# Layer-1 message buffer and slot sums: two message buffers, one wide PE sum per chunk, slot partials folded in the node transpose

A Trainium2 kernel in raw Bass, reviewed for correctness before it was run.

## The reference

~~~python
import numpy as np
import jax
import jax.numpy as jnp
def _softmax(x, axis=-1):
    return jax.nn.softmax(x, axis=axis)
def _gelu(x):
    return jax.nn.gelu(x, approximate=True)
def _silu(x):
    return jax.nn.silu(x)
def _sigmoid(x):
    return jax.nn.sigmoid(x)
def _layernorm(x, axis=-1, eps=1e-05):
    m = jnp.mean(x, axis=axis, keepdims=True)
    v = jnp.var(x, axis=axis, keepdims=True)
    return (x - m) / jnp.sqrt(v + eps)
def _scatter_add(tgt, idx, src, axis=0):
    return tgt.at[idx].add(src)
def _segment_sum(src, seg, n):
    return jax.ops.segment_sum(src, seg, n)
kernel_name = 'mk_gnn_preln_d2_gnn_r8_08af9c'
def setup_inputs(seed: int=0):
    np.random.seed(seed)
    _w = jnp.asarray
    def _rec_inputs():
        import jax
        import jax.numpy as jnp
        _gk = jax.random.key(seed)
        x = -0.000202 + 1 * jax.random.normal(jax.random.fold_in(_gk, 1), (12500, 64), jnp.float32)
        _s = jax.random.randint(jax.random.fold_in(_gk, 2), (200000,), 0, 12500, jnp.int32)
        _d = jax.random.randint(jax.random.fold_in(_gk, 3), (200000,), 0, 12500, jnp.int32)
        _loop = jnp.arange(12500, dtype=jnp.int32)
        src = jnp.concatenate([_s, _d, _loop])
        dst = jnp.concatenate([_d, _s, _loop])
        _o = jnp.argsort(dst, stable=True)
        src = src[_o]
        dst = dst[_o]
        return (x, src, dst)
    x, src, dst = _rec_inputs()
    def _L0_gnn_setup():
        import jax, jax.numpy as jnp
        import numpy as np
        N_SRC = 12500
        N_EDGES = 125000
        IN_FEATS = 64
        N_CLASSES = 64
        key = jax.random.key(seed)
        k1, k2, k3, k4, k5 = jax.random.split(key, 5)
        x = jax.random.normal(k1, (N_SRC, IN_FEATS), dtype=jnp.float32)
        W_self = jax.random.normal(k2, (IN_FEATS, N_CLASSES), dtype=jnp.float32) / np.sqrt(IN_FEATS)
        W_neigh = jax.random.normal(k3, (IN_FEATS, N_CLASSES), dtype=jnp.float32) / np.sqrt(IN_FEATS)
        b = jnp.zeros((N_CLASSES,), dtype=jnp.float32)
        src = jax.random.randint(k4, (N_EDGES,), 0, N_SRC, dtype=jnp.int32)
        dst = jax.random.randint(k5, (N_EDGES,), 0, N_SRC, dtype=jnp.int32)
        return {'x': x, 'W_self': W_self, 'W_neigh': W_neigh, 'b': b, 'src': src, 'dst': dst, 'num_dst': N_SRC}
    _L0_gnn_all = _L0_gnn_setup()
    _L0_gnn_in = {k: v for k, v in _L0_gnn_all.items() if k in ('W_self', 'W_neigh', 'b')}
    del _L0_gnn_all
    def _L1_gnn_setup():
        import jax, jax.numpy as jnp
        import numpy as np
        N_NODES = 12500
        N_EDGES = 125000
        D = 64
        H = 128
        key = jax.random.key(seed)
        ks = jax.random.split(key, 12)
        x = jax.random.normal(ks[0], (N_NODES, D), dtype=jnp.float32)
        start = jax.random.randint(ks[1], (N_EDGES,), 0, N_NODES)
        end = jax.random.randint(ks[2], (N_EDGES,), 0, N_NODES)
        def w(k, fan_in, shape):
            return jax.random.normal(k, shape, dtype=jnp.float32) / jnp.sqrt(jnp.float32(fan_in))
        We1 = w(ks[3], 2 * D, (2 * D, H))
        be1 = jnp.zeros((H,), jnp.float32)
        We2 = w(ks[4], H, (H, 1))
        be2 = jnp.zeros((1,), jnp.float32)
        Wn1 = w(ks[5], 3 * D, (3 * D, H))
        bn1 = jnp.zeros((H,), jnp.float32)
        Wn2 = w(ks[6], H, (H, D))
        bn2 = jnp.zeros((D,), jnp.float32)
        return {'x': x, 'start': start, 'end': end, 'We1': We1, 'be1': be1, 'We2': We2, 'be2': be2, 'Wn1': Wn1, 'bn1': bn1, 'Wn2': Wn2, 'bn2': bn2}
    _L1_gnn_all = _L1_gnn_setup()
    _L1_gnn_in = {k: v for k, v in _L1_gnn_all.items() if k in ('We1', 'be1', 'We2', 'be2', 'Wn1', 'bn1', 'Wn2', 'bn2')}
    del _L1_gnn_all
    return {'x': x, 'src': src, 'dst': dst, 'L0_gnn_W_self': _L0_gnn_in['W_self'], 'L0_gnn_W_neigh': _L0_gnn_in['W_neigh'], 'L0_gnn_b': _L0_gnn_in['b'], 'L1_gnn_We1': _L1_gnn_in['We1'], 'L1_gnn_be1': _L1_gnn_in['be1'], 'L1_gnn_We2': _L1_gnn_in['We2'], 'L1_gnn_be2': _L1_gnn_in['be2'], 'L1_gnn_Wn1': _L1_gnn_in['Wn1'], 'L1_gnn_bn1': _L1_gnn_in['bn1'], 'L1_gnn_Wn2': _L1_gnn_in['Wn2'], 'L1_gnn_bn2': _L1_gnn_in['bn2']}
def reference(x, src, dst, L0_gnn_W_self, L0_gnn_W_neigh, L0_gnn_b, L1_gnn_We1, L1_gnn_be1, L1_gnn_We2, L1_gnn_be2, L1_gnn_Wn1, L1_gnn_bn1, L1_gnn_Wn2, L1_gnn_bn2):
    import jax
    import jax.numpy as jnp
    def _L0_gnn_ref(x, W_self, W_neigh, b, src, dst, num_dst):
        import jax, jax.numpy as jnp
        import numpy as np
        N_SRC = 12500
        N_EDGES = 125000
        IN_FEATS = 64
        N_CLASSES = 64
        msgs = x[src]
        summed = jax.ops.segment_sum(msgs, dst, num_segments=num_dst)
        deg = jax.ops.segment_sum(jnp.ones((src.shape[0],), x.dtype), dst, num_segments=num_dst)
        h_neigh = summed / jnp.maximum(deg, 1.0)[:, None]
        h_dst = x[:num_dst]
        h = h_dst @ W_self + h_neigh @ W_neigh + b
        return jax.nn.relu(h)
    def _L1_gnn_ref(x, start, end, We1, be1, We2, be2, Wn1, bn1, Wn2, bn2):
        import jax, jax.numpy as jnp
        import numpy as np
        N_NODES = 12500
        N_EDGES = 125000
        D = 64
        H = 128
        n = x.shape[0]
        xs = x[start]
        edge_inputs = jnp.concatenate([xs, x[end]], axis=1)
        h = jax.nn.relu(edge_inputs @ We1 + be1)
        e = jax.nn.sigmoid(h @ We2 + be2)
        m = e * xs
        m_sum = jax.ops.segment_sum(m, end, num_segments=n)
        m_max = jax.ops.segment_max(m, end, num_segments=n)
        m_max = jnp.where(jnp.isneginf(m_max), jnp.float32(0.0), m_max)
        messages = jnp.concatenate([m_max, m_sum], axis=-1)
        node_inputs = jnp.concatenate([messages, x], axis=1)
        h2 = jax.nn.relu(node_inputs @ Wn1 + bn1)
        x_out = h2 @ Wn2 + bn2 + x
        return x_out
    h = jnp.maximum(_layernorm(x, axis=-1), 0.0)
    x = x + _L0_gnn_ref(h, L0_gnn_W_self, L0_gnn_W_neigh, L0_gnn_b, src, dst, 12500)
    h = jnp.maximum(_layernorm(x, axis=-1), 0.0)
    x = x + _L1_gnn_ref(h, src, dst, L1_gnn_We1, L1_gnn_be1, L1_gnn_We2, L1_gnn_be2, L1_gnn_Wn1, L1_gnn_bn1, L1_gnn_Wn2, L1_gnn_bn2)
    return x
_drawn_inputs = setup_inputs
def setup_inputs(seed=0):
    import zlib
    import numpy as np
    out = dict(_drawn_inputs(seed))
    spreads = {'L0_gnn_b': (0.0, 0.1),
     'L1_gnn_be1': (0.0, 0.1),
     'L1_gnn_bn1': (0.0, 0.415),
     'L1_gnn_bn2': (0.0, 0.1)}
    factors = {}
    for name, (base, spread) in spreads.items():
        noise = np.random.default_rng([zlib.crc32(name.encode()), seed]).standard_normal(out[name].shape)
        drawn = base * np.exp(spread * noise) if base else spread * noise
        out[name] = jnp.asarray(drawn.astype(out[name].dtype))
    for name, factor in factors.items():
        out[name] = (out[name] * factor).astype(out[name].dtype)
    return out
~~~

## The kernel before

This version passed the check below.

Parts that the change does not touch are left out, as marked.

~~~python
from contextlib import ExitStack
import concourse.bass as bass
from concourse import mybir
F32 = mybir.dt.float32
BF16 = mybir.dt.bfloat16
I32 = mybir.dt.int32
ALU = mybir.AluOpType
ACT = mybir.ActivationFunctionType
AX = mybir.AxisListType
P = 128
EPS = 1e-5
SLOTS = 4
STAGES = 2
STAGE_COLS = 16
GROUP_COLS = STAGES * STAGE_COLS
PLACES = GROUP_COLS // SLOTS
STAGE_CHUNKS = STAGE_COLS // SLOTS
RUN = 64
BINS = 64
PARTS = 5
PCOLS = 2
EARLY = 12
READY = (16, 48, 80)
EPIECES = len(READY)
PIECE = EARLY // EPIECES
GROUP_PIECES = 6
WINDOW = 32
RROW = EARLY + RUN
FAR_KEY = float(1 << 20)
WORDS = 4
PIECES = 3
PAIRS = P // 2
SUBS = 4
SUB_PAIRS = PAIRS // SUBS
BANK_PAIRS = 4
PAIR_GROUPS = PAIRS // BANK_PAIRS
BANK = 512
XSEMS = 16
# ... lines 39 to 58 left out
def gnn_kernel(nc, x, src, dst, w_self, w_neigh, b0, we1, be1, we2, be2, wn1, bn1, wn2, bn2, out):
    N, D = x.shape
    E = src.shape[0]
    H = we1.shape[1]
    T = -(-N // P)
    NP = T * P
    NROWS = NP + P
    FULL = N // P
    REST = N - FULL * P
    TPAIRS = T // 2
    REC_PART = -(-T // 7)
    FIRST_E = READY[0] // 2
    GROUPS_E = -(-EPIECES * T // GROUP_PIECES)
    GROUPS_L0 = TPAIRS - FIRST_E
    GROUPS_OF = [s * T // GROUP_PIECES // 2 * 2 for s in range(EPIECES)] + [GROUPS_L0 - 1]
# ... lines 74 to 76 left out
    ROW = max(r for r in range(1, T * D // (PARTS * PCOLS) + 1) if E % r == 0)
    TOP = E // ROW
    PASS = PARTS * PCOLS
    SITER = -(-(T + 1) // PASS)
    SCOLS = SITER * PASS
    THALF = 7
    TITER = T // (2 * THALF)
    assert TITER * 2 * THALF == T and T <= P and THALF * (SLOTS + 1) >= GROUP_COLS
    SRC_ROWS = -(-(E + RUN) // RUN)
    SRC_PAD = SRC_ROWS * RUN - E
    MAXCOLS = E + T * (SLOTS + 1)
    ECHUNKS = EARLY // SLOTS
    MAXCHUNKS = MAXCOLS // SLOTS + T * (1 + ECHUNKS)
    MAXBLOCKS = E // RUN + T + 1
    STREAM = (MAXCOLS // RUN + 3 + THALF) * RUN
    def dram(name, shape, dt):
        return nc.dram_tensor(name, shape, dt).ap()
# ... lines 94 to 101 left out
    WROW = D + H
    OWN = WORDS + H + 2 * D
    B_AT, X_AT, H_AT = WORDS, WORDS + H, WORDS + H + D
    own_rows = dram("own_rows", (NP, OWN), F32)
    hA_table = dram("hA_table", (NROWS, WROW), F32)
    EROW = EARLY * WROW
    PROW = PIECE * WROW
    early_rows = dram("early_rows", (P, EPIECES * T * PROW), F32)
    with ExitStack() as ctx:
        def sb(name, shape, dt=F32):
            return ctx.enter_context(nc.sbuf_tensor(name, shape, dt))
        def psum(name, shape):
            return ctx.enter_context(nc.psum_tensor(name, shape, F32))
        def sem(name):
            return ctx.enter_context(nc.semaphore(name))
        ident = sb("ident", [P, P])
        ident_b = sb("ident_b", [P, P], BF16)
        upper = sb("upper", [P, P])
        next_p = sb("next_p", [P, P])
        first_p = sb("first_p", [P, P])
        ones = sb("ones", [P, P])
        w_cat = sb("w_cat", [2 * D, D])
        w_ab = sb("w_ab", [D + 1, 2 * H])
        w_n1a = sb("w_n1a", [2 * D, H])
        w_n1b = sb("w_n1b", [D, H])
        w_n2 = sb("w_n2", [H, D])
        b0_row = sb("b0_row", [1, D])
        bn2_row = sb("bn2_row", [1, D])
        bn1_col = sb("bn1_col", [H, 1])
        be2_col = sb("be2_col", [P, 1])
        eps_col = sb("eps_col", [P, 1])
        we2_rows = sb("we2_rows", [P, H])
        src_tail = sb("src_tail", [1, SRC_PAD], I32)
        zeros = sb("zeros", [P, WROW])
        zcols = sb("zcols", [P, RUN], I32)
        rec = sb("rec", [P, T, WORDS], I32)
# ... lines 138 to 148 left out
        HOT_LO, HOT_HI = 2 * SUB_PAIRS * P, 2 * SUB_PAIRS * 2 * T
# ... lines 150 to 211 left out
        one1 = sb("one1", [1, T])
        cat = sb("cat", [P, 2 * D])
        catT = sb("catT", [P, P])
        hT = sb("hT", [D + 1, P])
        h_tile = sb("h_tile", [P, D])
        h2T = sb("h2T", [H, P])
        stats = sb("stats", [P, 6])
        mv = sb("mv", [P, 2])
        std = sb("std", [P, 1])
        rstd = sb("rstd", [P, 1])
        pre = sb("pre", [P, SLOTS, H])
        act_w = sb("act_w", [P, SLOTS, H])
        z = sb("z", [P, SLOTS])
        msg = sb("msg", [P, SLOTS, D])
        run_max = sb("run_max", [P, SLOTS, D])
        win = sb("win", [P, 2, RUN], I32)
        src_lo = sb("src_lo", [P, 2 * RUN], I32)
        src_hi = sb("src_hi", [P, 2 * RUN], I32)
        idx_lo = sb("idx_lo", [P, 2 * RUN], BF16)
        idx_hi = sb("idx_hi", [P, 2 * RUN], BF16)
        iota_lo2 = sb("iota_lo2", [P, P, 2], BF16)
        iota_hi2 = sb("iota_hi2", [P, 2, T, 2], BF16)
        iota_p = sb("iota_p", [P, P], I32)
        xh = sb("xh", [P, 2, 3 * D])
        sum3 = sb("sum3", [P, D])
        normed = sb("normed", [P, D])
# ... lines 238 to 251 left out
        RING_END = (GROUP_COLS + SLOTS - 1) * WROW
# ... lines 253 to 425 left out
        TAB_DMAS = 16 * 3
        X_DMAS = 16 * 2
        W_DMAS = 16 * 14
# ... lines 429 to 431 left out
        def _(pool):
# ... lines 433 to 537 left out
            def gather_layer(ly, table, places):
                with in_one_block(pool, 0, groups(pool)) as g:
                    for h in range(STAGES):
                        wait_alone(pool, ly.staged[h], 16 * (g + 1))
                        for c in range(STAGE_CHUNKS * h, STAGE_CHUNKS * (h + 1)):
                            wait_alone(pool, ly.used, g * GROUP_COLS + (c + 1) * SLOTS)
                            for s in range(SLOTS):
                                col = (c * SLOTS + s) % STAGE_COLS
# ... lines 546 to 561 left out
        def _(sp):
# ... lines 563 to 570 left out
            EVEN = E // P * P
# ... lines 572 to 575 left out
            sp.dma_start(extra_rows.rearrange("(t p) d -> p t d", p=P),
                         zeros[:, 0:D].unsqueeze(1).to_broadcast([P, T, D])).then_inc(s_xzero, 16)
            sp.dma_start(ranked_rows.rearrange("(t p) w -> p t w", p=P),
                         zeros[:, 0:RROW].bitcast(I32).unsqueeze(1).to_broadcast([P, T, RROW])).then_inc(s_rzero, 16)
            sorted_by_tile = sorted_rows.rearrange("(t p) w -> p t w", p=P)
            with in_one_block(sp, 0, TITER) as it:
# ... lines 582 to 594 left out
            def load_late(it, h):
                sp.dma_start(runs[:, h, :, :], ranked_by_tile[:, bass.ds(it * (2 * THALF) + h * THALF, THALF), EARLY:RROW]
                             ).then_inc(s_late[h], 16)
            def write_tiles(it, h, more=True):
                _, before = tile_slots(sp, it * (2 * THALF) + h * THALF)
                wait_alone(sp, s_mask, it * (2 * THALF) + (h + 1) * THALF)
# ... lines 601 to 612 left out
            def store_early(j, e):
                wait_alone(sp, s_eg[e], j * (16 * PIECE) - (FIRST_E - 1) * (16 * PIECE))
                sp.dma_start(early_rows[:, bass.ds(j * (GROUP_PIECES * PROW) + (e - FIRST_E * GROUP_PIECES) * PROW, PROW)],
                             ebuf[:, e, :, :].rearrange("p k w -> p (k w)")).then_inc(s_ew[e], 16)
            def next_tiles(q, edges=True):
                wait_alone(sp, s_x1, q * 2 - 3)
                load_nodes(q * 2 - 2, 0)
# ... lines 620 to 693 left out
            def relay_layer(ly, mirror):
                n = groups(sp)
                with in_one_block(sp, 0, n) as g:
                    for h in range(STAGES):
                        for c in range(STAGE_CHUNKS * h, STAGE_CHUNKS * (h + 1)):
                            sp.wait_ge(ly.got[c], 16 * SLOTS * (g + 1))
                            if mirror and c == 0:
                                sp.dma_start(ring1[:, GROUP_COLS:GROUP_COLS + SLOTS - 1, :],
                                             ring1[:, 0:SLOTS - 1, :]).then_inc(s_mirror, 16)
                                sp.wait_ge(s_mirror, 16 * (g + 1))
                            sp.sem_inc(ly.landed, SLOTS)
                        next_cols = bass.ds(g * GROUP_COLS + GROUP_COLS + h * STAGE_COLS, STAGE_COLS)
                        sp.dma_start(stage[:, h, :], stream[:, next_cols]).then_inc(ly.staged[h], 16)
                for h in range(STAGES):
                    wait_alone(sp, ly.staged[h], 16 * (n + 1))
            for h in range(STAGES):
                sp.dma_start(stage[:, h, :], stream[:, h * STAGE_COLS:(h + 1) * STAGE_COLS]).then_inc(l1.staged[h], 16)
            relay_layer(l1, True)
        @block.vector
        def _(v):
            st = Steps(v, s_dve, wait_alone)
            def bc(t, n):
                return t.unsqueeze(2).to_broadcast([t.shape[0], t.shape[1], n])
            def bc_mid(t, n):
                return t.unsqueeze(1).to_broadcast([t.shape[0], n, t.shape[1]])
            v.memset(ones[:, :], 1.0).then_inc(s_zero, 1)
            st.done(v.memset(zeros[:, :], 0.0))
            st.done(v.memset(one1[:, :], 1.0))
            st.done(v.memset(src_tail[:, :], 0))
            st.done(v.memset(runs_m[:, :, :], 0))
            st.done(v.memset(zcols[:, :], 0))
            st.done(v.memset(eps_col[:, :], EPS))
            st.done(v.memset(iota_hi2[:, :, :, :], -1.0))
            st.done(v.memset(hT[D:D + 1, :], 1.0))
            st.link(v.memset(x_nodes[REST // 32 * 32:P, FULL, :], 0.0))
            v.memset(stats[:, :], 0.0).then_inc(s_zero, 1)
            v.wait_ge(s_const, 9)
            st.link(v.tensor_copy(q_node[:, :], q_i[:, :]))
            v.tensor_scalar(q_mid[:, :], q_node[:, :], -0.5, None, ALU.add).then_inc(s_q, 1)
            v.wait_ge(s_top, 16)
            v.tensor_copy(top[:, :], top_i[:, :]).then_inc(s_q, 1)
            st.done(v.tensor_copy(iota_bin[:, :], iota_i[:, 0:BINS]))
            st.done(v.tensor_copy(ident_b[:, :], ident[:, :]))
            st.done(v.tensor_copy(iota_lo2[:, :, :], bc(iota_p[:, :], 2)))
            for h in range(2):
                half = slice(h * (P // 2), (h + 1) * (P // 2))
                st.done(v.tensor_copy(iota_hi2[half, h, :, :], bc(iota_p[half, 1:T + 1], 2)))
            st.done(v.tensor_copy(iota_run[:, :], iota_i[:, :]))
            st.done(v.tensor_copy(tile_rank[:, :], tile_i[:, :]))
            def rows_of(at, after):
                v.wait_ge(s_bal, after)
                st.link(v.tensor_scalar(row[:, at], balance[:, at], 0.5, TOP / 2 - 1, ALU.mult, ALU.add))
                st.link_alone(v.tensor_scalar(row[:, at], row[:, at], 0.0, None, ALU.max))
            def stage_rows(at, a):
# ... lines 748 to 783 left out
            v.wait_ge(s_hd, 1)
            v.tensor_reduce(tile_deg[:, :], ps_t[0:T, 0:P], AX.X, ALU.max).then_inc(s_topmax, 1)
            v.wait_ge(s_hd, 2)
            st.link(v.tensor_copy(node_deg[:, :], ps_y[0:1, 0:T]))
# ... lines 788 to 790 left out
            v.tensor_scalar(thr[:, :], thr[:, :], (READY[0] + 1) * P - 0.5, None, ALU.add).then_inc(s_thr, 1)
            def layer_norm_relu(rows, to, scratch, n, count):
                st.link(v.tensor_reduce(cols[:, 0:n], rows, AX.X, ALU.add))
                st.link(v.tensor_scalar(cols[:, 0:n], cols[:, 0:n], 1.0 / D, None, ALU.mult))
                st.link(v.tensor_tensor(to, rows, bc(cols[:, 0:n], D), ALU.subtract))
                st.link(v.tensor_tensor(scratch, to, to, ALU.mult))
                v.tensor_reduce(cols2[:, 0:n], scratch, AX.X, ALU.add).then_inc(s_var, 1)
                v.wait_ge(s_std, count)
                st.link(v.reciprocal(cols3[:, 0:n], cols3[:, 0:n]))
# ... lines 800 to 822 left out
            def sort_tiles(tiles_at, next_at, h, count, tails):
# ... lines 824 to 828 left out
                v.scalar_tensor_tensor(out=rows_sb[:, tiles_at, WINDOW:RUN], in0=runs[:, h, :, WINDOW:RUN], scalar=float(P),
                                       in1=valid[:, :, WINDOW:RUN], op0=ALU.add, op1=ALU.mult).then_inc(s_srt, 1)
                wait_alone(v, s_srt, tails)
                if next_at is not None:
# ... lines 833 to 843 left out
            def stage_sorted(tiles_at, h, count):
                st.link(v.tensor_scalar(valid[:, :, :], valid[:, :, :], -1.0, None, ALU.mult))
                v.scalar_tensor_tensor(out=rows_sb[:, tiles_at, 0:WINDOW], in0=skey[:, :, :], scalar=-(FAR_KEY + P),
                                       in1=valid[:, :, 0:WINDOW], op0=ALU.add, op1=ALU.mult).then_inc(s_srt, 1)
                wait_alone(v, s_srt, count)
            SORT = 1 + 1 + 7 * (WINDOW // 8) + 7 * (WINDOW // 8 - 1) + 1
# ... lines 850 to 912 left out
            v.scalar_tensor_tensor(out=row_at[:, :, 0], in0=cols[:, :], scalar=float(RROW), in1=early_n[:, :],
                                   op0=ALU.mult, op1=ALU.add).then_inc(s_rec, 1)
            v.wait_ge(s_mxr, 1)
            st.link(v.tensor_scalar(over[:, :], over[:, :], float(1 - BINS), 0.0, ALU.add, ALU.max))
# ... lines 917 to 1031 left out
            def mean_of(q, c):
# ... lines 1033 to 1038 left out
                v.scalar_tensor_tensor(out=cat[:, D:2 * D], in0=sum3[:, :], scalar=rdeg[:, bass.ds(q * 2 + c, 1)],
                                       in1=xh[:, c, 2 * D:3 * D], op0=ALU.mult, op1=ALU.add).then_inc(s_cat, 1)
                v.tensor_copy(cat[:, 0:D], xh[:, c, D:2 * D]).then_inc(s_cat, 1)
            def new_x(q, c):
                if not isinstance(q, int) or q:
                    wait_alone(v, s_ownw[c], q * 16)
                wait_alone(v, s_y, q * 2 + (c + 1))
                v.scalar_tensor_tensor(out=node[:, c, X_AT:H_AT], in0=ps_new, scalar=0.0, in1=xh[:, c, 0:D],
                                       op0=ALU.max, op1=ALU.add).then_inc(s_x1, 1)
                wait_alone(v, s_x1, q * 2 + (c + 1))
                st.link_alone(v.bn_stats(stats[:, :], node[:, c, X_AT:H_AT]))
                v.bn_aggr(mv[:, :], stats[:, :]).then_inc(s_var1, 1)
            def new_h(q, c):
# ... lines 1052 to 1055 left out
                if not isinstance(q, int) or q:
                    wait_alone(v, s_hAw[c], q * 16)
                v.tensor_scalar(node[:, c, H_AT:OWN], normed[:, :], 0.0, None, ALU.max).then_inc(s_h1, 1)
                v.tensor_copy(node[:, c, 0:WORDS].bitcast(I32), at_tile(rec, q * 2 + c)).then_inc(s_h1, 1)
            def phase(q, c, new=True, ids=True, mean=True, last=True, late=None):
                if new:
                    hot_rows(q, c, 0)
# ... lines 1063 to 1089 left out
            PER_Q = 10
# ... lines 1091 to 1131 left out
            with v.If(highest_degree(v) > RUN):
                wait_alone(v, s_wr, 16 * (T // THALF))
                wait_alone(v, s_words, 16)
                with v.Fori(0, T) as i:
# ... lines 1136 to 1139 left out
                    with v.Fori(0, n) as b:
# ... lines 1141 to 1147 left out
                        gen.link(v.tensor_scalar(left, left, float(-RUN), None, ALU.add))
                        wait_alone(v, s_blkm, before + b + 1)
                        wait_alone(v, s_blkw, (before + b + 1) * 16)
                        v.nop()
            first = st.now()
            v.sem_inc(s_finished, 1)
            def own_at(i, lo, hi):
                return own[:, bass.ds(i & 3, 1), lo:hi]
            def late_rows(slot):
                return ring1[:, bass.ds(slot & (GROUP_COLS - 1), SLOTS), :]
            def early_rows_of(i, e):
                return early[:, bass.ds((i & 1) * EARLY + e * SLOTS, SLOTS), :]
            def pre_act(rows, i):
                v.tensor_tensor(pre[:, :, :], rows[:, :, D:WROW],
                                ps_b[:, bass.ds(i & 1, 1), :].to_broadcast([P, SLOTS, H]), ALU.add).then_inc(s_pre, 1)
            def weigh(w):
                v.wait_ge(s_pre, w + 1)
                v.scalar_tensor_tensor(out=act_w[:, :, :], in0=pre[:, :, :], scalar=0.0,
                                       in1=bc_mid(ps_we2, SLOTS), op0=ALU.max, op1=ALU.mult).then_inc(s_act, 1)
            def score(w):
                v.wait_ge(s_act, w + 1)
                v.tensor_reduce(z[:, :], act_w[:, :, :], AX.X, ALU.add).then_inc(s_z, 1)
            def message(w, rows):
                v.wait_ge(s_gate, w + 1)
                v.wait_ge(s_msgf, w + 1)
                v.tensor_tensor(msg[:, :, :], rows[:, :, 0:D], bc(gate[:, :], D), ALU.mult).then_inc(s_msg, 1)
            def maximum(w):
                v.wait_ge(s_msg, w + 1)
                v.wait_ge(s_acc, w + 1)
                return v.tensor_tensor(run_max[:, :, :], run_max[:, :, :], msg[:, :, :], ALU.max)
            def first_chunk(i, before):
                wait_alone(v, s_second, i + 2)
                wait_alone(v, s_el, i * 16 + 16)
                pre_act(early_rows_of(i, 0), i)
            def tile(i, before_it, next_it):
                slots, slots_before, n, before = walk.tile()
                def beside(w, rows, rows_before):
                    pre_act(rows, i)
                    message(w - 1, rows_before)
                    weigh(w)
                    maximum(w - 1).then_inc(s_acc, 1)
                    score(w)
                w = v.snap(before + 1)
                pre_act(early_rows_of(i, 1), i)
                message(before, early_rows_of(i, 0))
                weigh(w)
                v.wait_ge(s_msg, before + 1)
                v.wait_ge(s_acc, before + 1)
                v.tensor_copy(run_max[:, :, :], msg[:, :, :]).then_inc(s_acc, 1)
                score(w)
                for e in range(2, ECHUNKS):
                    w = v.snap(before + e)
                    beside(w, early_rows_of(i, e), early_rows_of(i, e - 1))
                w = v.snap(before + ECHUNKS)
                v.wait_ge(l1.landed, slots_before + SLOTS)
                beside(w, late_rows(slots_before), early_rows_of(i, ECHUNKS - 1))
                w = v.snap(before + ECHUNKS + 1)
                slot_1 = v.snap(slots_before + first_late(slots), min_val=1, max_val=MAXCOLS)
                v.wait_ge(l1.landed, slot_1 + SLOTS)
                beside(w, late_rows(slot_1), late_rows(slots_before))
                walk.go_on(slots, slots_before, n, before, next_it)
                with v.If(n > ECHUNKS + 2):
                    with v.Fori(ECHUNKS + 1, n - 1) as c:
                        w = v.snap(before + c + 1)
                        slot = v.snap(slot_1 + c * SLOTS - ECHUNKS * SLOTS)
                        v.wait_ge(l1.landed, slot + SLOTS)
                        beside(w, late_rows(slot), late_rows(slot - SLOTS))
                last = v.snap(before + n - 1)
                if next_it is not None:
                    first_chunk(next_it, last + 1)
                message(last, late_rows(slots_before + slots - SLOTS))
                if next_it is not None:
                    weigh(last + 1)
                maximum(last).then_inc(s_cmax, 1)
                if next_it is not None:
                    score(last + 1)
                if before_it is not None:
                    wait_alone(v, l1.catT, i)
                wait_alone(v, s_cmax, i + 1)
                v.tensor_reduce(cat[:, 0:D], run_max[:, :, :].rearrange("p s d -> p d s"), AX.X, ALU.max
                                ).then_inc(s_acc, 1)
            v.sem_inc(s_acc, 1)
            walk = Walk(v, "walk_v")
            first_chunk(0, 0)
            weigh(0)
            score(0)
            tile(0, None, 1)
            with in_one_block(v, 1, T - 1) as i:
                tile(i, i - 1, i + 1)
            def stage_out(tiles_at, h):
                v.tensor_copy(out_rows[:, h, :, :], out_ranked[:, tiles_at, :]).then_inc(s_outs, 1)
                v.tensor_copy(out_idx[:, h, :, :], ranked[:, tiles_at, 0:2]).then_inc(s_outs, 1)
            wait_alone(v, s_dve, st.now())
            wait_alone(v, s_finished, T - 1)
# ... lines 1242 to 1251 left out
        def _(act):
# ... lines 1253 to 1275 left out
            load(w_ab[D:D + 1, 0:H], zeros[0:1, 0:H])
            act.dma_start(h0_table[0:P, :], zeros[:, 0:D]).then_inc(s_h0w, 16)
            act.dma_start(hA_table[0:P, :], zeros[:, :]).then_inc(s_row, 16)
            h0_by_tile = h0_table[P:NROWS, :].rearrange("(t p) d -> p t d", p=P)
            with in_one_block(act, 0, 2 * TITER) as g:
# ... lines 1281 to 1288 left out
            def evict(q, c, g):
# ... lines 1290 to 1293 left out
                act.activation(counts[:, c, nodes, :].rearrange("p (b h) t -> p b (h t)", h=2),
                               ps_pairs[g & 1][:, :].rearrange("p (b w) -> p b w", b=BANK_PAIRS)[:, :, 0:2 * T],
                               ACT.Copy).then_inc(s_count, 1)
            def h1_copy(q, c):
                wait_alone(act, s_h1T, q * 2 + (c + 1))
                act.activation(hT[0:D, :], ps_T[0:D, :], ACT.Copy).then_inc(s_h1Ts, 1)
            def ab_copies(q, c):
                wait_alone(act, s_ab, q * 2 + (c + 1))
                act.activation(node[:, c, OWN:OWN + H], ps_ab[:, 0:H], ACT.Copy).then_inc(s_abs, 1)
                act.activation(node[:, c, B_AT:X_AT], ps_ab[:, H:2 * H], ACT.Copy).then_inc(s_abs, 1)
            def table_store(q, c):
                wait_alone(act, s_abs, q * 4 + (2 * c + 2))
                act.dma_start(hA_table[bass.ds(q * (2 * P) + (c + 1) * P, P), :], node[:, c, H_AT:H_AT + WROW]
                              ).then_inc(s_hAw[c], 16)
            def cat_copy(q, c):
                wait_alone(act, s_catT, q * 2 + (c + 1))
                act.activation(catT[:, :], ps_T, ACT.Copy).then_inc(s_catTs, 1)
            def root(q, c):
                wait_alone(act, s_var1, q * 2 + (c + 1))
                act.activation(std[:, :], mv[:, 1:2], ACT.Sqrt, bias=eps_col[:, 0:1]).then_inc(s_std1, 1)
            def phase(q, c, new=True, mean=True, last=True):
                for g in range(PAIR_GROUPS):
                    if new:
# ... lines 1317 to 1359 left out
                        act.wait_ge(s_el, 16 * i)
                    load_early(i, i)
            def copy_b(i):
                act.activation(ps_b[:, bass.ds(i & 1, 1), :], own[:, bass.ds(i & 3, 1), B_AT:X_AT], ACT.Copy
                               ).then_inc(s_second, 1)
            def gate_of(w):
                act.wait_ge(s_z, w + 1)
                act.activation(gate[:, :], z[:, :], ACT.Sigmoid, bias=be2_col[:, 0:1]).then_inc(s_gate, 1)
            def sum_out(i):
                act.activation(h_tile[:, :], own[:, bass.ds(i & 3, 1), H_AT:OWN].rearrange("p a b -> p (a b)"),
                               ACT.Copy).then_inc(l1.cat, 1)
                act.wait_ge(l1.sum, i + 1)
                act.activation(cat[:, D:2 * D], ps_sum[:, 0:D], ACT.Copy).then_inc(l1.cat, 1)
            def output_copy(i):
                act.wait_ge(l1.y, i + 1)
                act.activation(at_tile(out_ranked, i), ps_y[:, 0:D], ACT.Copy).then_inc(s_finished, 1)
            def sum_copies(i):
                act.wait_ge(l1.catT, i + 1)
                act.activation(catT[:, :], ps_t[:, 0:P], ACT.Copy).then_inc(l1.catTs, 1)
                act.activation(hT[0:D, :], ps_u[0:D, 0:P], ACT.Copy).then_inc(l1.catTs, 1)
            def hidden(i):
                act.wait_ge(s_hid, i + 1)
                act.activation(h2T[:, :], ps_h[:, 0:P], ACT.Relu, bias=bn1_col[:, 0:1]).then_inc(s_hids, 1)
            def gates(i, before_it, own_next, early_next, next_it):
                slots, slots_before, n, before = walk.tile()
# ... lines 1385 to 1407 left out
                if next_it is not None:
                    gate_of(before + n)
            act.activation(ps_we2, we2_rows[:, :], ACT.Copy).then_inc(s_second, 1)
            act.wait_ge(s_own, 16)
            copy_b(0)
# ... lines 1413 to 1424 left out
        def _(pe):
            pe.wait_ge(s_const, 9)
            pe.wait_ge(s_start, 1)
            pe.matmul(ps_u[:, 0:T], next_p[:, :], start[:, 0:T], start=True, stop=False)
            pe.matmul(ps_u[:, 0:T], first_p[:, :], start[:, 1:T + 1], start=False, stop=True).then_inc(s_end, 1)
            pe.wait_ge(s_topmax, 1)
            pe.transpose(ps_t[0:T, 0:P], deg[:, :], ident[:, :]).then_inc(s_hd, 1)
            pe.wait_ge(s_topmax, 2)
            pe.transpose(ps_y[0:1, 0:T], tile_deg[:, :], ident[0:T, 0:T]).then_inc(s_hd, 1)
            pe.wait_ge(s_thr, 1)
            pe.matmul(ps_y[:, 2 * D:2 * D + 1], ones[0:1, 0:P], thr[0:1, 0:1], start=True, stop=True).then_inc(s_thrb, 1)
            pe.wait_ge(s_bins, 1)
            pe.matmul(ps_t[:, 0:BINS], ones[:, :], bin_tot[:, :], start=True, stop=True)
            pe.matmul(ps_u[:, 0:BINS], upper[:, :], bin_tot[:, :], start=True, stop=True).then_inc(s_binp, 1)
            pe.wait_ge(s_degf, 1)
            pe.transpose(ps_h[0:1, 0:P], classes[:, 0:1], ident[:, :]).then_inc(s_mxr, 1)
            pe.wait_ge(s_ctl, 4)
            pe.wait_ge(s_w, W_DMAS)
            def sum_add(rows):
                return pe.matmul(ps_sum[:, 0:D], ident[:, :], rows, start=False, stop=False, skip_group_check=True)
            def sum_stop():
                return pe.matmul(ps_sum[:, 0:D], zeros[0:1, 0:P], zeros[0:1, 0:D], start=False, stop=True,
                                 skip_group_check=True)
            def edge_transposes(q, k):
                wait_alone(pe, s_prep, (q + k // 2) * 2 + 2)
                half = slice((k & 1) * PAIRS, ((k & 1) + 1) * PAIRS)
                for w, ids in ((0, idx_lo), (1, idx_hi)):
                    last = pe.transpose(ps_val[:, w, :], ids[half, :], ident_b[half, half])
                last.then_inc(s_tr, 1)
            def pairs(q, c, g):
                if g % 4 == 0:
                    wait_alone(pe, s_hot, q * (4 * SUBS) + (c * (2 * SUBS) + 2 * (g // 4) + 2))
                if not isinstance(q, int) or q * 2 + c or g > 1:
                    wait_alone(pe, s_count, q * (2 * PAIR_GROUPS) + (c * PAIR_GROUPS + g - 1))
                for i in range(BANK_PAIRS):
                    at = (g % 4) * BANK_PAIRS + i
                    last = pe.matmul(ps_pairs[g & 1][:, i * (BANK // 2):i * (BANK // 2) + 2 * T],
                                     hot_lo[:, (g // 4) & 1, at // 2, :, at % 2],
                                     hot_hi[:, (g // 4) & 1, at // 2, :, at % 2], start=True, stop=True)
                last.then_inc(s_pairs, 1)
            def sums(c, lo, hi):
# ... lines 1466 to 1470 left out
            def h1_transpose(q, c):
                wait_alone(pe, s_h1, q * 4 + (2 * c + 2))
                pe.transpose(ps_T[0:D, :], node[:, c, H_AT:OWN], ident[:, :]).then_inc(s_h1T, 1)
            def ab(q, c):
                wait_alone(pe, s_h1Ts, q * 2 + (c + 1))
                pe.matmul(ps_ab, hT[:, :], w_ab[:, :], start=True, stop=True).then_inc(s_ab, 1)
            def cat_transpose(q, c):
                wait_alone(pe, s_cat, q * 4 + (2 * c + 2))
                if not isinstance(q, int) or q * 2 + c:
                    wait_alone(pe, s_abs, q * 4 + 2 * c)
                pe.transpose(ps_T, cat[:, :], ident[:, :]).then_inc(s_catT, 1)
            def product(q, c):
                wait_alone(pe, s_catTs, q * 2 + (c + 1))
                pe.matmul(ps_new, catT[:, :], w_cat[:, :], start=True, stop=False)
                pe.matmul(ps_new, ones[0:1, 0:P], b0_row[:, :], start=False, stop=True).then_inc(s_y, 1)
            def phase(q, c, new=True, ids=True, old=True, mean=True, last=True):
                per = -(-T // (PAIR_GROUPS - 2))
                for g in range(PAIR_GROUPS):
# ... lines 1489 to 1499 left out
                    if g == 3 and last:
                        ab(q - 2 + c, 1 - c)
                    if g == 7 and mean:
                        cat_transpose(q - 1, c)
                    if g == 9 and mean:
                        product(q - 1, c)
            edge_transposes(0, 0)
# ... lines 1507 to 1510 left out
            phase(2, 0)
            phase(2, 1)
            with in_one_block(pe, 3, T // 2 - 1) as q:
                phase(q, 0)
                phase(q, 1)
            q = T // 2 - 1
            phase(q, 0)
            phase(q, 1, ids=False)
            phase(q + 1, 0, new=False, ids=False)
            phase(q + 1, 1, new=False, ids=False, old=False)
            phase(q + 2, 0, new=False, ids=False, old=False, mean=False)
            pe.sem_inc(l1.used, GROUP_COLS)
            pe.sem_inc(s_msgf, 1)
            def chunk_sum(w, first=False):
                wait_alone(pe, s_msg, w + 1)
                for k in range(SLOTS):
                    last = pe.matmul(ps_sum[:, 0:D], ident[:, :], msg[:, k, :], start=first and k == 0, stop=False,
                                     skip_group_check=True)
                last.then_inc(s_msgf, 1)
            def own_at(i, lo, hi):
                return own[:, bass.ds(i & 3, 1), lo:hi].rearrange("p a b -> p (a b)")
            def sum_transposes(i, chunks):
                wait_alone(pe, s_acc, chunks + 1)
                wait_alone(pe, l1.cat, i * 2 + 2)
                pe.transpose(ps_u[0:D, 0:P], h_tile[:, :], ident[:, :])
                pe.transpose(ps_t[:, 0:P], cat[:, :], ident[:, :]).then_inc(l1.catT, 1)
            def hidden(i):
                wait_alone(pe, l1.catTs, i * 2 + 2)
                pe.matmul(ps_h[:, 0:P], w_n1a[:, :], catT[:, :], start=True, stop=False)
                pe.matmul(ps_h[:, 0:P], w_n1b[:, :], hT[0:D, :], start=False, stop=True).then_inc(s_hid, 1)
            def output(i):
                wait_alone(pe, s_hids, i + 1)
                wait_alone(pe, s_finished, i + 1)
                pe.matmul(ps_y[:, 0:D], h2T[:, :], w_n2[:, :], start=True, stop=False)
                pe.matmul(ps_y[:, 0:D], ones[0:1, 0:P], bn2_row[:, :], start=False, stop=False)
                pe.matmul(ps_y[:, 0:D], ident[:, :], own_at(i, H_AT, OWN), start=False, stop=False)
                pe.matmul(ps_y[:, 0:D], ident[:, :], own_at(i, X_AT, H_AT), start=False, stop=True).then_inc(l1.y, 1)
            def tile(before_it, next_it):
                slots, slots_before, n, before = walk.tile()
                if before_it is not None:
                    sum_transposes(before_it, before)
                chunk_sum(before, first=True)
                if before_it is not None:
                    hidden(before_it)
                for e in range(1, ECHUNKS):
                    chunk_sum(before + e)
                if before_it is not None:
                    output(before_it)
                walk.go_on(slots, slots_before, n, before, next_it)
                wait_alone(pe, s_msg, before + (ECHUNKS + 1))
                with pe.Fori(0, first_late(slots)) as s:
                    s = nc.s_assert_within(s, 0, SLOTS - 1, skip_runtime_bounds_check_because="a slot of the chunk")
                    sum_add(msg[:, bass.ds(s, 1), :].rearrange("p c w -> p (c w)")).then_inc(l1.used, 1)
                pe.matmul(ps_sum[:, 0:D], zeros[0:1, 0:P], zeros[0:1, 0:D], start=False, stop=False,
                          skip_group_check=True).then_inc(s_msgf, 1)
                with pe.Fori(ECHUNKS + 1, n) as c:
                    w = pe.snap(before + c)
                    pe.wait_ge(s_msg, w + 1)
                    for s in range(SLOTS):
                        last = sum_add(msg[:, s, :])
                    last.then_inc(s_msgf, 1)
                    pe.sem_inc(l1.used, SLOTS)
                sum_stop().then_inc(l1.sum, 1)
            walk = Walk(pe, "walk_pe")
            tile(None, 1)
            with in_one_block(pe, 1, T - 1) as i:
                tile(i - 1, i + 1)
            tile(T - 2, None)
            sum_transposes(T - 1, pe.snap(walk.before, min_val=0, max_val=MAXCHUNKS))
            hidden(T - 1)
            output(T - 1)
_INS = ['x', 'src', 'dst', 'L0_gnn_W_self', 'L0_gnn_W_neigh', 'L0_gnn_b', 'L1_gnn_We1', 'L1_gnn_be1', 'L1_gnn_We2',
        'L1_gnn_be2', 'L1_gnn_Wn1', 'L1_gnn_bn1', 'L1_gnn_Wn2', 'L1_gnn_bn2']
def kernel(**inputs):
# ... lines 1585 to 1590 left out
    for name in _INS:
        a = _np.ascontiguousarray(inputs[name])
        arrays[f"in_{name}_dram"] = a
        args.append(nc.dram_tensor(f"in_{name}_dram", a.shape, _mybir.dt.from_np(a.dtype), kind="ExternalInput").ap())
    args.append(nc.dram_tensor("out_dram", inputs['x'].shape, _mybir.dt.float32, kind="ExternalOutput").ap())
# ... lines 1596 to 1599 left out
~~~

## The change

The change lets VectorE write the messages of one chunk while TensorE still sums the chunk before, by giving `msg` two halves chosen by the parity of the chunk number. Four 64-column identity matmuls per chunk become one 256-column matmul, so each slot keeps its own partial sum in `ps_sum`. The four partials go into a new tensor `ends`. Four accumulating identity matmuls then transpose and add them, with the maximum carried in slot 0 and zeros elsewhere.

~~~diff
--- before.py
+++ after.py
@@ -115,8 +115,9 @@
         def sem(name):
             return ctx.enter_context(nc.semaphore(name))
         ident = sb("ident", [P, P])
         ident_b = sb("ident_b", [P, P], BF16)
+        ones_row = sb("ones_row", [1, SLOTS * D])
         upper = sb("upper", [P, P])
         next_p = sb("next_p", [P, P])
         first_p = sb("first_p", [P, P])
         ones = sb("ones", [P, P])
@@ -221,9 +222,10 @@
         rstd = sb("rstd", [P, 1])
         pre = sb("pre", [P, SLOTS, H])
         act_w = sb("act_w", [P, SLOTS, H])
         z = sb("z", [P, SLOTS])
-        msg = sb("msg", [P, SLOTS, D])
+        msg = sb("msg", [P, 2, SLOTS, D])
+        ends = sb("ends", [P, SLOTS, 2 * D])
         run_max = sb("run_max", [P, SLOTS, D])
         win = sb("win", [P, 2, RUN], I32)
         src_lo = sb("src_lo", [P, 2 * RUN], I32)
         src_hi = sb("src_hi", [P, 2 * RUN], I32)
@@ -718,8 +720,9 @@
                 return t.unsqueeze(1).to_broadcast([t.shape[0], n, t.shape[1]])
             v.memset(ones[:, :], 1.0).then_inc(s_zero, 1)
             st.done(v.memset(zeros[:, :], 0.0))
             st.done(v.memset(one1[:, :], 1.0))
+            st.done(v.memset(ones_row[:, :], 1.0))
             st.done(v.memset(src_tail[:, :], 0))
             st.done(v.memset(runs_m[:, :, :], 0))
             st.done(v.memset(zcols[:, :], 0))
             st.done(v.memset(eps_col[:, :], EPS))
@@ -1156,8 +1159,10 @@
             def late_rows(slot):
                 return ring1[:, bass.ds(slot & (GROUP_COLS - 1), SLOTS), :]
             def early_rows_of(i, e):
                 return early[:, bass.ds((i & 1) * EARLY + e * SLOTS, SLOTS), :]
+            def messages(w):
+                return msg[:, bass.ds(w & 1, 1), :, :].rearrange("p a s d -> p (a s) d")
             def pre_act(rows, i):
                 v.tensor_tensor(pre[:, :, :], rows[:, :, D:WROW],
                                 ps_b[:, bass.ds(i & 1, 1), :].to_broadcast([P, SLOTS, H]), ALU.add).then_inc(s_pre, 1)
             def weigh(w):
@@ -1169,13 +1174,13 @@
                 v.tensor_reduce(z[:, :], act_w[:, :, :], AX.X, ALU.add).then_inc(s_z, 1)
             def message(w, rows):
                 v.wait_ge(s_gate, w + 1)
                 v.wait_ge(s_msgf, w + 1)
-                v.tensor_tensor(msg[:, :, :], rows[:, :, 0:D], bc(gate[:, :], D), ALU.mult).then_inc(s_msg, 1)
+                v.tensor_tensor(messages(w), rows[:, :, 0:D], bc(gate[:, :], D), ALU.mult).then_inc(s_msg, 1)
             def maximum(w):
                 v.wait_ge(s_msg, w + 1)
                 v.wait_ge(s_acc, w + 1)
-                return v.tensor_tensor(run_max[:, :, :], run_max[:, :, :], msg[:, :, :], ALU.max)
+                return v.tensor_tensor(run_max[:, :, :], run_max[:, :, :], messages(w), ALU.max)
             def first_chunk(i, before):
                 wait_alone(v, s_second, i + 2)
                 wait_alone(v, s_el, i * 16 + 16)
                 pre_act(early_rows_of(i, 0), i)
@@ -1190,11 +1195,11 @@
                 w = v.snap(before + 1)
                 pre_act(early_rows_of(i, 1), i)
                 message(before, early_rows_of(i, 0))
                 weigh(w)
-                v.wait_ge(s_msg, before + 1)
-                v.wait_ge(s_acc, before + 1)
-                v.tensor_copy(run_max[:, :, :], msg[:, :, :]).then_inc(s_acc, 1)
+                wait_alone(v, s_msg, before + 1)
+                wait_alone(v, s_acc, before + 1)
+                v.tensor_copy(run_max[:, :, :], messages(before)).then_inc(s_acc, 1)
                 score(w)
                 for e in range(2, ECHUNKS):
                     w = v.snap(before + e)
                     beside(w, early_rows_of(i, e), early_rows_of(i, e - 1))
@@ -1223,10 +1228,11 @@
                     score(last + 1)
                 if before_it is not None:
                     wait_alone(v, l1.catT, i)
                 wait_alone(v, s_cmax, i + 1)
-                v.tensor_reduce(cat[:, 0:D], run_max[:, :, :].rearrange("p s d -> p d s"), AX.X, ALU.max
+                v.tensor_reduce(ends[:, 0, 0:D], run_max[:, :, :].rearrange("p s d -> p d s"), AX.X, ALU.max
                                 ).then_inc(s_acc, 1)
+            st.done(v.memset(ends[:, 1:SLOTS, 0:D], 0.0))
             v.sem_inc(s_acc, 1)
             walk = Walk(v, "walk_v")
             first_chunk(0, 0)
             weigh(0)
@@ -1368,9 +1374,9 @@
             def sum_out(i):
                 act.activation(h_tile[:, :], own[:, bass.ds(i & 3, 1), H_AT:OWN].rearrange("p a b -> p (a b)"),
                                ACT.Copy).then_inc(l1.cat, 1)
                 act.wait_ge(l1.sum, i + 1)
-                act.activation(cat[:, D:2 * D], ps_sum[:, 0:D], ACT.Copy).then_inc(l1.cat, 1)
+                act.activation(ends[:, :, D:2 * D], ps_sum[:, 0:SLOTS * D].rearrange("p (s d) -> p s d", d=D), ACT.Copy).then_inc(l1.cat, 1)
             def output_copy(i):
                 act.wait_ge(l1.y, i + 1)
                 act.activation(at_tile(out_ranked, i), ps_y[:, 0:D], ACT.Copy).then_inc(s_finished, 1)
             def sum_copies(i):
@@ -1439,12 +1445,12 @@
             pe.wait_ge(s_degf, 1)
             pe.transpose(ps_h[0:1, 0:P], classes[:, 0:1], ident[:, :]).then_inc(s_mxr, 1)
             pe.wait_ge(s_ctl, 4)
             pe.wait_ge(s_w, W_DMAS)
-            def sum_add(rows):
-                return pe.matmul(ps_sum[:, 0:D], ident[:, :], rows, start=False, stop=False, skip_group_check=True)
+            def sum_add(rows, n=1):
+                return pe.matmul(ps_sum[:, 0:n * D], ident[:, :], rows, start=False, stop=False, skip_group_check=True)
             def sum_stop():
-                return pe.matmul(ps_sum[:, 0:D], zeros[0:1, 0:P], zeros[0:1, 0:D], start=False, stop=True,
+                return pe.matmul(ps_sum[:, 0:SLOTS * D], zeros[0:1, 0:P], ones_row[0:1, :], start=False, stop=True,
                                  skip_group_check=True)
             def edge_transposes(q, k):
                 wait_alone(pe, s_prep, (q + k // 2) * 2 + 2)
                 half = slice((k & 1) * PAIRS, ((k & 1) + 1) * PAIRS)
@@ -1519,22 +1525,24 @@
             phase(q + 1, 0, new=False, ids=False)
             phase(q + 1, 1, new=False, ids=False, old=False)
             phase(q + 2, 0, new=False, ids=False, old=False, mean=False)
             pe.sem_inc(l1.used, GROUP_COLS)
-            pe.sem_inc(s_msgf, 1)
+            pe.sem_inc(s_msgf, 2)
+            def messages(w):
+                return msg[:, bass.ds(w & 1, 1), :, :].rearrange("p a s d -> p (a s d)")
             def chunk_sum(w, first=False):
                 wait_alone(pe, s_msg, w + 1)
-                for k in range(SLOTS):
-                    last = pe.matmul(ps_sum[:, 0:D], ident[:, :], msg[:, k, :], start=first and k == 0, stop=False,
-                                     skip_group_check=True)
-                last.then_inc(s_msgf, 1)
+                pe.matmul(ps_sum[:, 0:SLOTS * D], ident[:, :], messages(w), start=first, stop=False,
+                          skip_group_check=True).then_inc(s_msgf, 1)
             def own_at(i, lo, hi):
                 return own[:, bass.ds(i & 3, 1), lo:hi].rearrange("p a b -> p (a b)")
             def sum_transposes(i, chunks):
                 wait_alone(pe, s_acc, chunks + 1)
                 wait_alone(pe, l1.cat, i * 2 + 2)
                 pe.transpose(ps_u[0:D, 0:P], h_tile[:, :], ident[:, :])
-                pe.transpose(ps_t[:, 0:P], cat[:, :], ident[:, :]).then_inc(l1.catT, 1)
+                for k in range(SLOTS):
+                    last = pe.matmul(ps_t[:, 0:P], ends[:, k, :], ident[:, :], start=k == 0, stop=k == SLOTS - 1)
+                last.then_inc(l1.catT, 1)
             def hidden(i):
                 wait_alone(pe, l1.catTs, i * 2 + 2)
                 pe.matmul(ps_h[:, 0:P], w_n1a[:, :], catT[:, :], start=True, stop=False)
                 pe.matmul(ps_h[:, 0:P], w_n1b[:, :], hT[0:D, :], start=False, stop=True).then_inc(s_hid, 1)
@@ -1552,24 +1560,23 @@
                 chunk_sum(before, first=True)
                 if before_it is not None:
                     hidden(before_it)
                 for e in range(1, ECHUNKS):
-                    chunk_sum(before + e)
+                    chunk_sum(pe.snap(before + e))
                 if before_it is not None:
                     output(before_it)
                 walk.go_on(slots, slots_before, n, before, next_it)
                 wait_alone(pe, s_msg, before + (ECHUNKS + 1))
+                late_at = pe.snap(((before + ECHUNKS) & 1) * SLOTS)
                 with pe.Fori(0, first_late(slots)) as s:
                     s = nc.s_assert_within(s, 0, SLOTS - 1, skip_runtime_bounds_check_because="a slot of the chunk")
-                    sum_add(msg[:, bass.ds(s, 1), :].rearrange("p c w -> p (c w)")).then_inc(l1.used, 1)
+                    sum_add(msg[:, :, :, :].rearrange("p a s d -> p (a s) d")[:, bass.ds(late_at + s, 1), :].rearrange("p c w -> p (c w)")).then_inc(l1.used, 1)
                 pe.matmul(ps_sum[:, 0:D], zeros[0:1, 0:P], zeros[0:1, 0:D], start=False, stop=False,
                           skip_group_check=True).then_inc(s_msgf, 1)
                 with pe.Fori(ECHUNKS + 1, n) as c:
                     w = pe.snap(before + c)
                     pe.wait_ge(s_msg, w + 1)
-                    for s in range(SLOTS):
-                        last = sum_add(msg[:, s, :])
-                    last.then_inc(s_msgf, 1)
+                    sum_add(messages(w), SLOTS).then_inc(s_msgf, 1)
                     pe.sem_inc(l1.used, SLOTS)
                 sum_stop().then_inc(l1.sum, 1)
             walk = Walk(pe, "walk_pe")
             tile(None, 1)
~~~

## The check

The check is the build for the chip, then a run in the instruction-level simulator with its race detector on. The run must end, and the outputs must be finite and agree with the reference within bounds. The ways it can end:

A. it passes
B. a data race: two accesses to the same memory (SBUF, PSUM or DRAM) that nothing orders, a PSUM bank conflict among them
C. a semaphore race: a wait that different increments can meet, or an increment or clear that is not ordered with a wait and can change what the wait sees
D. deadlock or hang: instructions wait on each other for ever, whether the build finds the cycle, the simulator stops, or the run times out
E. NaN or inf turns up in an output or on the way
F. wrong values: finite, but they differ from the reference by more than the check allows
G. a read of memory that was never written or still holds another tile's data, or an access out of bounds
H. the build refuses the kernel: no space, an operand or instruction that the hardware rules do not allow, or a check of the builder such as low-precision accumulation
I. the chip stops the program with an error

## The review, before the run

**`msg` halves.** VectorE writes `messages(w)`; TensorE and VectorE's `maximum(w)` read it.
- `pe.sem_inc(s_msgf, 2)` plus one increment per chunk makes `v.wait_ge(s_msgf, w + 1)` mean that chunks 0..w-2 are summed. Chunk w-2 is the last user of half `w & 1`.
- Messages 0 and 1 start on the credit of two; message 2 needs chunk 0.
- VectorE's own reuse is also closed: `maximum(w-1)` waited for `s_acc >= w`, so `maximum(w-2)` is complete before `message(w)`.
- At a tile boundary, `wait_alone(v, s_cmax, i + 1)` covers the last maximum.

**Increments of `s_msgf`.** Each chunk gives exactly one:
- three early `chunk_sum` calls;
- the zero matmul for the first late chunk;
- one per trip of `Fori(ECHUNKS + 1, n)`.

That is n per tile, equal to n messages. The TensorE wait `s_msg >= w + 1` is unchanged.

**First late chunk.** `late_at` is 0 or 4 and `s` is 0..3, so the index is 0..7 in a dimension of 8. Parity `(before + ECHUNKS) & 1` matches VectorE's `messages(w)`. The sums land in columns 0:D, which is harmless because all four groups are added later.

**`ps_sum`.**
- `chunk_sum(before, first=True)` starts all 256 columns, so later matmuls accumulate everywhere.
- `sum_stop` adds `zeros` times `ones_row`, exactly 0, over 256 columns. `zeros` itself has only 192.
- 256 fp32 values are 1 KiB, inside one bank (Trainium skill, "PSUM — Partial Sum Buffer").
- `hidden` and `output` start other groups while this one is open, and the old version already did so. `ps_sum` therefore does not share a bank with them.
- The next tile's start follows `sum_transposes`, which waits for `l1.cat`, so ScalarE has finished reading. The declared width of `ps_sum` is not shown.

**`ends`.**
- VectorE writes slot 0's first half after `wait_alone(v, l1.catT, i)`.
- ScalarE writes all second halves after `l1.sum >= i + 1`. That increment comes behind the previous tile's transposes in TensorE order.
- TensorE reads after `s_acc >= chunks + 1` and `l1.cat >= 2i + 2`.
- `s_acc` gets 1 + n per tile accumulated: the copy, n-2 maxima and the reduce. The wait therefore falls exactly on the reduce.
- `ends` is fully initialised: slot 0 by the reduce, slots 1..3 by the memset, the D:2D parts by ScalarE.

**Least trusted place.** `st.done(v.memset(ends[:, 1:SLOTS, 0:D], 0.0))` increments `s_dve`, and nothing waits for that count until the end of the layer. TensorE's read is ordered through later VectorE increments of `s_acc`. If completion on VectorE is taken in order, this holds. The VectorE queue is strict FIFO, and the old kernel already relies on in-order completion on TensorE: only the last of several matmuls signals. A stricter detector would flag this one. A `link` would remove the doubt.

**`ones_row`.** It is memset among the first constants, before `st.link(v.memset(x_nodes...))`, so it is as well ordered as `zeros`.

**Transposition by matmul.** `ends[:, k, :]` stationary and `ident` moving give the transpose. Rows 0:D receive max + 0 + 0 + 0 and rows D:2D the sum of four partials. The operands should be finite, since empty slots appear to read table rows written as zero. The new summation order is a rounding matter only.

**Relaxed ordering elsewhere.** VectorE may now run one chunk further ahead.
- `gate` reuse is guarded by `s_msg` before `score`.
- The early buffers are read by VectorE only.
- `l1.used` is still released after `s_msg`.
- No wait became stricter, so no new cycle appears. Hidden ScalarE code could wait on `s_msgf`, but nothing shown suggests it.

**Build.** The new tensors add about 4 KiB per partition. Two dynamic operands in one `tensor_tensor` already occurred in `pre_act`. More address registers are needed, and the moves to `wait_alone` and `pe.snap` look aimed at that.

Chances: A 67%, B 13%, C 2%, D 3%, E 1%, F 4%, G 2%, H 7%, I 1%.

Forecast: A

## The result

The version failed with a semaphore race.

~~~text
SemaphoreRace: PE (I-13023) increments semaphore 164:s_used1 from 85 to 89 and is not ordered after Pool (I-2547)'s wait for it >= 84, which can be met by PE (I-12996) (incremented it to 82), PE (I-12996) (incremented it to 83), PE (I-12996) (incremented it to 84) and also by this update: on hardware the wait may pass after either.
~~~

## The repair

A later version passed the same check. Against the failing version:

~~~diff
--- before.py
+++ after.py
@@ -1563,19 +1563,20 @@
                 for e in range(1, ECHUNKS):
                     chunk_sum(pe.snap(before + e))
                 if before_it is not None:
                     output(before_it)
                 walk.go_on(slots, slots_before, n, before, next_it)
                 wait_alone(pe, s_msg, before + (ECHUNKS + 1))
                 late_at = pe.snap(((before + ECHUNKS) & 1) * SLOTS)
                 with pe.Fori(0, first_late(slots)) as s:
                     s = nc.s_assert_within(s, 0, SLOTS - 1, skip_runtime_bounds_check_because="a slot of the chunk")
-                    sum_add(msg[:, :, :, :].rearrange("p a s d -> p (a s) d")[:, bass.ds(late_at + s, 1), :].rearrange("p c w -> p (c w)")).then_inc(l1.used, 1)
+                    sum_add(msg[:, :, :, :].rearrange("p a s d -> p (a s) d")[:, bass.ds(late_at + s, 1), :].rearrange("p c w -> p (c w)"))
+                    pe.sem_inc(l1.used, 1)
                 pe.matmul(ps_sum[:, 0:D], zeros[0:1, 0:P], zeros[0:1, 0:D], start=False, stop=False,
                           skip_group_check=True).then_inc(s_msgf, 1)
                 with pe.Fori(ECHUNKS + 1, n) as c:
                     w = pe.snap(before + c)
                     pe.wait_ge(s_msg, w + 1)
                     sum_add(messages(w), SLOTS).then_inc(s_msgf, 1)
                     pe.sem_inc(l1.used, SLOTS)
                 sum_stop().then_inc(l1.sum, 1)
             walk = Walk(pe, "walk_pe")
~~~

## Why

**Two kinds of increment on one semaphore.** TensorE raises `l1.used` in two ways inside `tile`. In the first late chunk, each slot's matmul carries the increment, so it fires when the matmul completes:

`... .rearrange("p c w -> p (c w)")).then_inc(l1.used, 1)`

In the following `pe.Fori(ECHUNKS + 1, n)` it is a separate instruction:

`pe.sem_inc(l1.used, SLOTS)`

A separate increment waits for earlier matmuls to be dispatched, not to complete (the Trainium skill, "PSUM — Partial Sum Buffer", says this of an increment on a trailing nop). Unless something else orders them, the `+4` can overtake the `+1`s before it.

**What ordered them before.** Both lines stood in the passing version. The first Fori trip has w = before + ECHUNKS + 1 and waits for `s_msg >= w + 1`, which is VectorE's `message(w)`. That message waits for `s_msgf >= w + 1`.
- With `pe.sem_inc(s_msgf, 1)`, this needs w sums: chunks 0..w-1. The last is before + ECHUNKS, the first late chunk. Its `s_msgf` increment sits on the zero matmul behind the slot loop, and matmuls complete in order, so every `+1` had landed before the `+4`.
- With `pe.sem_inc(s_msgf, 2)`, it needs w-1 sums: chunks 0..w-2, ending at the last early chunk. The slot loop is no longer covered.

From the second Fori trip on, w-2 is at least before + ECHUNKS, so only the first trip of each tile is exposed.

**The message.** Pool waits for `g * GROUP_COLS + (c + 1) * SLOTS`. With 32 and 4, the value 84 is g = 2, c = 4. I-12996 raises the count by one to 82, 83 and 84, so it is the slot-loop matmul. I-13023 goes from 85 to 89, and the only shown `+4` of this semaphore is the `sem_inc`. If it fires at 81, with the slot matmuls still in flight, 81 + 4 = 85 already meets 84. The wait thus has two possible causes.

**The repair.** It changes one statement: the slot matmul loses `.then_inc(l1.used, 1)` and `pe.sem_inc(l1.used, 1)` follows it. All increments of `l1.used` shown are now separate TensorE instructions in program order, so 84 is reached by one definite increment.

This is a cure, not a mask. `l1.used` tells Pool that VectorE has finished reading ring columns. The `s_msg` waits ahead of both increments establish that, and TensorE's matmuls read `msg`, not the ring. By the shown code, tying the release to the matmul's completion added nothing that Pool needs; part of Pool's gather is left out.

**Not involved.** The wide matmul, `ends`, `ones_row`, `late_at`, the transposing matmuls and the `wait_alone` changes play no part. All of them remain in the version that passes.

**Not settled.** The tool does not say why the old order was accepted; the `s_msgf` chain above is read from the code. It also does not explain why the increment to 85 is missing from its list; needing only 82 to 84 to get from 81 to 84 would fit. Restoring a credit of one should also restore the order (not run), but it would give up the second message buffer.

## On a chip

The order is open on a chip too, since a separate increment can fire while earlier matmuls are in flight (Trainium skill, "PSUM — Partial Sum Buffer"). By the shown code it would probably do no harm: both increments follow `s_msg` waits proving that VectorE has read the columns they release, so Pool would not overwrite unread ring data. No chip run is shown, and part of Pool's gather is left out.

## The review in hindsight

The review gave C 2% and forecast A. It worked out the decisive fact itself: the credit of two makes the wait "mean that chunks 0..w-2 are summed". It used that fact only for reuse of the `msg` halves.

The review stopped short at "`l1.used` is still released after `s_msg`." This is true, and it supports the safety of the ring data, but the review did not go on to ask whether `s_msg` still implies completion of the previous chunk's matmuls. The next remark, "No wait became stricter, so no new cycle appears", weighed the relaxation for deadlock only, not for order it might remove.

Listing the increments of `l1.used` would have shown it: `.then_inc(l1.used, 1)` on matmuls, followed by `pe.sem_inc(l1.used, SLOTS)`. Asking what holds the second behind the first leads to `s_msg`, then to `s_msgf`, then to chunk w-2, one chunk short.

The place it trusted least, the `ends` memset, drew no complaint and stands unchanged in the version that passes.

## What to carry to other kernels

When a buffer gains a second copy and its semaphore an extra credit, list what the old credit ordered besides the buffer itself. A chain through another engine may have been the only thing holding two increments of a third semaphore in order. On each semaphore, look for increments attached to engine instructions followed by separate `sem_inc` instructions on the same engine: the separate one can come first unless something else orders it behind them. Where one kind is used throughout instead, check that it still proves what the waiter needs: unless something else orders it behind them, a separate increment does not show that the matmuls before it have completed.
